# A change to a kernel

A Trainium2 kernel in Tile. Each change is traced through the code before it is run; then its result is given, and at the end why.

## The inputs

From the reference program:

~~~python
kernel_name = 'mk_sandwich_d1_jaxref_r8_a41854'
_drawn_inputs = setup_inputs
def setup_inputs(seed: int=0):
    np.random.seed(seed)
    _w = jnp.asarray
    def _L0_attn_setup():
        import jax, jax.numpy as jnp
        import numpy as np
        from jax import lax
        D_MODEL = 128
        STATE_DIM = 64
        BATCH = 4
        SEQ_LEN = 1024
        def _cayley_eigenvalues(a_params, n):
            half = n // 2
            a_full = jnp.zeros((n,), dtype=a_params.dtype)
            a_full = a_full.at[1:half + 1].set(a_params)
            a_full = a_full.at[half + 1:].set(-a_params[::-1][:n - half - 1])
            a_hat = jnp.fft.fft(a_full)
            omega = jnp.imag(a_hat)
            ones = jnp.ones_like(omega)
            num = lax.complex(ones, -omega)
            den = lax.complex(ones, omega)
            return num / den
        key = jax.random.key(seed)
        k1, k2, k3, k4 = jax.random.split(key, 4)
        u = jax.random.normal(k1, (BATCH, SEQ_LEN, D_MODEL), dtype=jnp.float32)
        a_params = jax.random.normal(k2, (STATE_DIM // 2,), dtype=jnp.float32) * 0.1
        B_w = jax.random.normal(k3, (STATE_DIM, D_MODEL), dtype=jnp.float32) / np.sqrt(D_MODEL)
        C_w = jax.random.normal(k4, (D_MODEL, STATE_DIM), dtype=jnp.float32) / np.sqrt(STATE_DIM)
        D = jnp.ones((D_MODEL,), dtype=jnp.float32)
        return {'u': u, 'a_params': a_params, 'B_w': B_w, 'C_w': C_w, 'D': D}
    _L0_attn_in = _L0_attn_setup()
    def _L0_ffn_setup():
        import jax, jax.numpy as jnp
        import numpy as np
        B, S, H = (2, 128, 128)
        E, F = (8, 512)
        GATE_TEMP = 0.1
        key = jax.random.key(seed)
        ks = jax.random.split(key, 6)
        s_h = 1.0 / np.sqrt(H)
        s_f = 1.0 / np.sqrt(F)
        return {'hidden_states': jax.random.normal(ks[0], (B, S, H), dtype=jnp.float32), 'w_router': jax.random.normal(ks[1], (H, E), dtype=jnp.float32) * s_h, 'w_gating': jax.random.normal(ks[2], (H, E), dtype=jnp.float32) * s_h, 'w_gate': jax.random.normal(ks[3], (E, H, F), dtype=jnp.float32) * s_h, 'w_up': jax.random.normal(ks[4], (E, H, F), dtype=jnp.float32) * s_h, 'w_down': jax.random.normal(ks[5], (E, F, H), dtype=jnp.float32) * s_f}
    _L0_ffn_in = _L0_ffn_setup()
    _d = {'L0_attn_u': _L0_attn_in['u'], 'L0_attn_a_params': _L0_attn_in['a_params'], 'L0_attn_B_w': _L0_attn_in['B_w'], 'L0_attn_C_w': _L0_attn_in['C_w'], 'L0_attn_D': _L0_attn_in['D'], 'L0_ffn_w_router': _L0_ffn_in['w_router'], 'L0_ffn_w_gating': _L0_ffn_in['w_gating'], 'L0_ffn_w_gate': _L0_ffn_in['w_gate'], 'L0_ffn_w_up': _L0_ffn_in['w_up'], 'L0_ffn_w_down': _L0_ffn_in['w_down']}
    _x0 = _d['L0_attn_u']
    _d['L0_attn_u'] = jax.random.normal(jax.random.fold_in(jax.random.key(seed), 1), (16, 512, 128), dtype=_x0.dtype)
    del _x0
    return _d
def setup_inputs(seed=0):
    import zlib
    import numpy as np
    out = dict(_drawn_inputs(seed))
    spreads = {'L0_attn_D': (1.0, 0.2)}
    factors = {}
    for name, (base, spread) in spreads.items():
        noise = np.random.default_rng([zlib.crc32(name.encode()), seed]).standard_normal(out[name].shape)
        drawn = base * np.exp(spread * noise) if base else spread * noise
        out[name] = jnp.asarray(drawn.astype(out[name].dtype))
    for name, factor in factors.items():
        out[name] = (out[name] * factor).astype(out[name].dtype)
    return out
~~~

## The kernel

This version passes the check below. Lines that stand in the diff are not repeated here, as marked.

~~~python
import math
from contextlib import ExitStack
import numpy as np
import concourse.bass as bass
import concourse.tile as tile
from concourse import mybir
from concourse._compat import with_exitstack
from concourse.masks import make_identity
F32 = mybir.dt.float32
F32R = mybir.dt.float32r
AF = mybir.ActivationFunctionType
ALU = mybir.AluOpType
AX = mybir.AxisListType
PSUM = bass.MemoryType.PSUM
DRAM = bass.MemoryType.DRAM
P = 128
T = 512
NT = T // P
D = 128
N = 64
E = 8
F = 512
NF = F // P
LAG = 3
LN_EPS = 1e-5
def sine_table():
    m = np.arange(N // 2)[:, None]
    j = (np.arange(2 * N) % N)[None, :]
    def sine(k):
        return np.where(k % (N // 2) == 0, 0.0, np.sin(2.0 * np.pi * (k % N) / N))
    return np.ascontiguousarray(-(sine(j * (m + 1)) + sine(j * m)).astype(np.float32))
# ... lines 32 to 42 stand in the diff
    ps_g = pool("ps_g", 2, space=PSUM)
    ps_u = pool("ps_u", 2, space=PSUM)
# ... lines 45 to 175 stand in the diff
                out=scr[:, :, q].rearrange("j k m -> k j m"),
# ... lines 177 to 318 stand in the diff
        mv, rs = ln_rstd(s6)
# ... lines 320 to 334 stand in the diff
    def up(n):
        b, e, fc = n // 32, n // 4 % 8, n % 4
# ... lines 337 to 423 stand in the diff
]
def kernel(**inputs):
    import concourse.bacc as _bacc
    from concourse.bass_utils import run_bass_kernel_spmd as _run
    nc = _bacc.Bacc("TRN2", target_bir_lowering=False, num_devices=1)
    arrays, args = {}, []
    for name in _INS + ["sines"]:
        a = np.ascontiguousarray(inputs[name]) if name in inputs else sine_table()
        arrays[f"in_{name}_dram"] = a
        args.append(
            nc.dram_tensor(f"in_{name}_dram", a.shape, mybir.dt.from_np(a.dtype), kind="ExternalInput").ap()
        )
    shape = tuple(inputs["L0_attn_u"].shape)
    args.append(nc.dram_tensor("out_0_dram", shape, F32, kind="ExternalOutput").ap())
    with tile.TileContext(nc) as tc:
        sandwich(tc, *args)
    r = _run(nc, [arrays], core_ids=[0])
    return r.results[0]["out_0_dram"]
~~~

## The check

Each version is built for the chip and then run in the instruction-level simulator with its race detector on. The run must end, and the outputs must be finite and agree with the reference within bounds. A version can fail by a data race, a semaphore race, a deadlock, NaN or inf, wrong values, a read of memory that it has not written, or a refusal by the build. The simulator fills memory that was never written with NaN and refuses most reads of bytes that still belong to an earlier tile. Tile gives a tile its slot at its first write; tiles of one tag take their slots in the order in which the code first writes them, while other ready work may be reordered; a deadlock over slots is found when the kernel is built.

## Change 1, to the kernel above

~~~diff
--- before.py
+++ after.py
@@ -32,11 +32,11 @@
 @with_exitstack
 def sandwich(ctx, tc, x, a_params, B_w, C_w, Dv, w_router, w_gating, w_gate, w_up, w_down, sines, out):
     nc = tc.nc
+    vec, act, pe, gp = nc.vector, nc.scalar, nc.tensor, nc.gpsimd
     NB = x.shape[0]
     pool = lambda name, bufs, **k: ctx.enter_context(tc.tile_pool(name=name, bufs=bufs, **k))
     const = pool("const", 1)
-    stage = pool("stage", 2)
-    fe2 = pool("fe2", 2)
+    fe = pool("fe", 1)
     small = pool("small", 3)
     hp = pool("h", 3)
     dram = pool("dram", 2, space=DRAM)
@@ -45,131 +45,147 @@
     ps_d = pool("ps_d", 2, space=PSUM)
     ps_f = pool("ps_f", 2, space=PSUM)
     ctx.enter_context(tc.manual_schedule())
+    def on_pe(b):
+        return b == 0 or b == NB - 1
     xts = {}
     def load_x(b):
-        xt = fe2.tile([P, NT, D], F32, name=f"xt{b}", tag="xt", bufs=2)
-        nc.sync.dma_start(out=xt, in_=x[b].rearrange("(c p) d -> p c d", p=P))
-        xts[b] = xt
+        xts[b] = fe.tile([P, NT, D], F32, name=f"xt{b}", tag="xt", bufs=2)
+        nc.sync.dma_start(out=xts[b], in_=x[b].rearrange("(c p) d -> p c d", p=P))
+    raw = {}
+    def load_w(e):
+        if e < 3:
+            gu = fe.tile([P, 2, T], F32, name=f"wgu{e}", tag="cwb", bufs=5)
+            ts = [gu[:, 0], gu[:, 1]]
+        else:
+            ts = [fe.tile([P, F], F32, name=f"w{k}{e}", tag="raw", bufs=4) for k in "gu"]
+        ts.append(fe.tile([P, F], F32, name=f"wd{e}", tag="raw", bufs=4))
+        nc.sync.dma_start(out=ts[0], in_=w_gate[e])
+        nc.sync.dma_start(out=ts[1], in_=w_up[e])
+        nc.sync.dma_start(
+            out=ts[2].rearrange("p (fc h) -> p fc h", fc=NF), in_=w_down[e].rearrange("(fc p) h -> p fc h", p=P)
+        )
+        raw[e] = ts
+    W = {}
+    def split_w(e, k, eng):
+        src = raw[e][k]
+        hi = const.tile([P, F], F32R, name=f"w{'gud'[k]}h{e}")
+        lo = const.tile([P, F], F32R, name=f"w{'gud'[k]}l{e}")
+        act.copy(hi, src)
+        eng.tensor_tensor(lo, src, hi.bitcast(F32), ALU.subtract)
+        W[k, e] = (hi, lo)
+    st = const.tile([N // 2, P], F32, name="st")
+    act.dma_start(out=st, in_=sines)
+    av = const.tile([N // 2, 1], F32, name="av")
+    act.dma_start(out=av, in_=a_params.unsqueeze(1))
     load_x(0)
-    st = const.tile([N // 2, P], F32, name="st")
-    nc.scalar.dma_start(out=st, in_=sines)
-    av = const.tile([N // 2, 1], F32, name="av")
-    nc.scalar.dma_start(out=av, in_=a_params.unsqueeze(1))
     bw = const.tile([P, D], F32, name="bw")
     cw2 = const.tile([D, 2, N], F32, name="cw2")
     for i in range(2):
-        nc.scalar.dma_start(out=bw[N * i : N * i + N], in_=B_w)
-        nc.scalar.dma_start(out=cw2[:, i], in_=C_w)
+        act.dma_start(out=bw[N * i : N * i + N], in_=B_w)
+        act.dma_start(out=cw2[:, i], in_=C_w)
     dbc = const.tile([P, D], F32, name="dbc")
-    nc.scalar.dma_start(out=dbc, in_=Dv.partition_broadcast(P))
+    act.dma_start(out=dbc, in_=Dv.partition_broadcast(P))
     wrg = const.tile([D, 2, E], F32, name="wrg")
-    nc.scalar.dma_start(out=wrg[:, 0], in_=w_router)
-    nc.scalar.dma_start(out=wrg[:, 1], in_=w_gating)
+    act.dma_start(out=wrg[:, 0], in_=w_router)
+    act.dma_start(out=wrg[:, 1], in_=w_gating)
+    for e in range(3):
+        load_w(e)
     ident = const.tile([P, P], F32, name="ident")
     make_identity(nc, ident)
     neghalf = const.tile([P, NT], F32, name="neghalf")
-    nc.gpsimd.memset(neghalf, -0.5)
+    gp.memset(neghalf, -0.5)
+    zero = const.tile([P, 1], F32, name="zero")
+    gp.memset(zero, 0.0)
     bases = const.tile([P, NT, 2, E], F32, name="bases")
-    nc.gpsimd.memset(bases[:, :, 0], math.e)
-    nc.gpsimd.memset(bases[:, :, 1], math.exp(10.0))
+    gp.memset(bases[:, :, 0], math.e)
+    gp.memset(bases[:, :, 1], math.exp(10.0))
     cwp = []
     for i in range(2):
         t = const.tile([P, NT, 32], F32, name=f"cwp{i}")
-        nc.gpsimd.memset(t, 0.0)
+        gp.memset(t, 0.0)
         cwp.append(t)
-    zero = const.tile([P, 1], F32, name="zero")
-    nc.gpsimd.memset(zero, 0.0)
-    raw = {}
-    def load_w(e):
-        ts = []
-        for nm, src in (("g", w_gate[e]), ("u", w_up[e])):
-            t = stage.tile([P, F], F32, name=f"w{nm}{e}", tag="raw", bufs=4)
-            nc.sync.dma_start(out=t, in_=src)
-            ts.append(t)
-        t = stage.tile([P, NF, D], F32, name=f"wd{e}", tag="raw", bufs=4)
-        nc.sync.dma_start(out=t, in_=w_down[e].rearrange("(fc p) h -> p fc h", p=P))
-        ts.append(t.rearrange("p fc h -> p (fc h)"))
-        raw[e] = ts
-    W = {}
-    def split_w(e, k):
-        nm = "gud"[k]
-        src = raw[e][k]
-        hi = const.tile([P, F], F32R, name=f"w{nm}h{e}")
-        lo = const.tile([P, F], F32R, name=f"w{nm}l{e}")
-        nc.scalar.copy(hi, src)
-        nc.gpsimd.tensor_tensor(lo, src, hi.bitcast(F32), ALU.subtract)
-        W[nm, e] = (hi, lo)
     tre = const.tile([P, T], F32, name="tre")
+    tim = fe.tile([P, T], F32, name="tim", tag="oo")
+    vec.memset(tre[:N, 0:1], 1.0)
+    vec.memset(tre[N:, 0:1], 0.0)
+    vec.memset(tim[:N, 0:1], 0.0)
+    vec.memset(tim[N:, 0:1], -1.0)
     def rotations():
-        tim = fe2.tile([P, T], F32, name="tim", tag="oo", bufs=1)
-        tmps = fe2.tile([P, T], F32, name="rtmp", tag="ob", bufs=1)
+        tmps = fe.tile([P, T], F32, name="rtmp", tag="ob")
         tmp, tm2 = tmps[:, : T // 2], tmps[:, T // 2 :]
         om = ps_f.tile([P, 1], F32, name="om", tag="f")
-        nc.tensor.matmul(om, st, av, start=True, stop=True)
-        v = nc.vector
-        nc.vector.memset(tre[:N, 0:1], 1.0)
-        nc.vector.memset(tre[N:, 0:1], 0.0)
-        nc.vector.memset(tim[:N, 0:1], 0.0)
-        nc.vector.memset(tim[N:, 0:1], -1.0)
+        pe.matmul(om, st, av, start=True, stop=True)
         oms = small.tile([P, 1], F32, name="oms", bufs=1)
-        v.tensor_copy(oms, om)
+        vec.tensor_copy(oms, om)
         den = small.tile([P, 1], F32, name="den", bufs=1)
-        v.tensor_scalar(den, oms, oms, 1.0, ALU.mult, ALU.add)
+        vec.tensor_scalar(den, oms, oms, 1.0, ALU.mult, ALU.add)
+        yield
         rd = small.tile([P, 1], F32, name="rd", bufs=1)
-        v.reciprocal(rd, den)
+        vec.reciprocal(rd, den)
+        yield
         z = small.tile([P, 2], F32, name="z0", tag="z", bufs=2)
-        v.tensor_scalar(z[:, 0:1], rd, 2.0, -1.0, ALU.mult, ALU.add)
-        v.scalar_tensor_tensor(z[:, 1:2], oms, -2.0, rd, ALU.mult, ALU.mult)
-        w = 1
+        vec.tensor_scalar(z[:, 0:1], rd, 2.0, -1.0, ALU.mult, ALU.add)
+        vec.scalar_tensor_tensor(z[:, 1:2], oms, -2.0, rd, ALU.mult, ALU.mult)
+        yield
+        w, k = 1, 0
         while w < T:
             zr, zi = z[:, 0:1], z[:, 1:2]
             last = 2 * w >= T
-            v.tensor_scalar(tmp[:, :w], tim[:, :w], zi, None, ALU.mult)
-            v.scalar_tensor_tensor(tre[:, w : 2 * w], tre[:, :w], zr, tmp[:, :w], ALU.mult, ALU.subtract)
             if not last:
-                v.tensor_scalar(tm2[:, :w], tim[:, :w], zr, None, ALU.mult)
-                v.scalar_tensor_tensor(tim[:, w : 2 * w], tre[:, :w], zi, tm2[:, :w], ALU.mult, ALU.add)
                 sq = small.tile([P, 2], F32, name="sq", bufs=2)
-                v.tensor_tensor(sq, z, z, ALU.mult)
-                zn = small.tile([P, 2], F32, name="zn", bufs=2)
-                v.tensor_tensor(zn[:, 0:1], sq[:, 0:1], sq[:, 1:2], ALU.subtract)
-                v.scalar_tensor_tensor(zn[:, 1:2], zr, 2.0, zi, ALU.mult, ALU.mult)
-                m = small.tile([P, 1], F32, name="m", bufs=2)
-                v.tensor_tensor(sq, zn, zn, ALU.mult)
-                v.tensor_tensor(m, sq[:, 0:1], sq[:, 1:2], ALU.add)
-                v.tensor_scalar(m, m, -0.5, 1.5, ALU.mult, ALU.add)
-                z = small.tile([P, 2], F32, name="z1", tag="z", bufs=2)
-                v.tensor_scalar(z, zn, m, None, ALU.mult)
-            w *= 2
+                zn = small.tile([P, 2], F32, name="zn", tag="z", bufs=2)
+                vec.tensor_tensor(sq, z, z, ALU.mult)
+                vec.scalar_tensor_tensor(zn[:, 1:2], zr, 2.0, zi, ALU.mult, ALU.mult)
+            vec.tensor_scalar(tmp[:, :w], tim[:, :w], zi, None, ALU.mult)
+            if not last:
+                vec.tensor_scalar(tm2[:, :w], tim[:, :w], zr, None, ALU.mult)
+                vec.tensor_tensor(zn[:, 0:1], sq[:, 0:1], sq[:, 1:2], ALU.subtract)
+            vec.scalar_tensor_tensor(tre[:, w : 2 * w], tre[:, :w], zr, tmp[:, :w], ALU.mult, ALU.subtract)
+            yield
+            if not last:
+                vec.scalar_tensor_tensor(tim[:, w : 2 * w], tre[:, :w], zi, tm2[:, :w], ALU.mult, ALU.add)
+                z = zn
+                if k % 3 == 2:
+                    sq = small.tile([P, 2], F32, name="sq", bufs=2)
+                    m = small.tile([P, 1], F32, name="m", bufs=1)
+                    vec.tensor_tensor(sq, z, z, ALU.mult)
+                    vec.tensor_tensor(m, sq[:, 0:1], sq[:, 1:2], ALU.add)
+                    vec.tensor_scalar(m, m, -0.5, 1.5, ALU.mult, ALU.add)
+                    z = small.tile([P, 2], F32, name="z1", tag="z", bufs=2)
+                    vec.tensor_scalar(z, zn, m, None, ALU.mult)
+                yield
+            w, k = 2 * w, k + 1
     bT = const.tile([D, P], F32, name="bT")
     cT = const.tile([P, D], F32, name="cT")
     def transposed_weights():
         pb = ps_f.tile([P, P], F32, name="pb", tag="f")
-        nc.tensor.transpose(pb, bw, ident)
-        nc.scalar.copy(bT, pb)
+        pe.transpose(pb, bw, ident)
+        act.copy(bT, pb)
         pc = ps_f.tile([P, P], F32, name="pc", tag="f")
-        nc.tensor.transpose(pc, cw2.rearrange("d i n -> d (i n)"), ident)
-        nc.scalar.copy(cT, pc)
+        pe.transpose(pc, cw2.rearrange("d i n -> d (i n)"), ident)
+        act.copy(cT, pc)
     def ln_stats(views):
         s6 = small.tile([P, NT, 6], F32, name="s6")
         for c in range(NT):
-            nc.vector.bn_stats(s6[:, c], views[c])
+            vec.bn_stats(s6[:, c], views[c])
         return s6
     def ln_rstd(s6):
         mv = small.tile([P, NT, 2], F32, name="mv")
         for c in range(NT):
-            nc.vector.bn_aggr(mv[:, c], s6[:, c])
+            vec.bn_aggr(mv[:, c], s6[:, c])
         ve = small.tile([P, NT], F32, name="ve")
-        nc.vector.tensor_scalar(ve, mv[:, :, 1], LN_EPS, None, ALU.add)
+        vec.tensor_scalar(ve, mv[:, :, 1], LN_EPS, None, ALU.add)
         rs = small.tile([P, NT], F32, name="rs")
-        nc.gpsimd.tensor_tensor(rs, ve, neghalf, ALU.pow)
+        gp.tensor_tensor(rs, ve, neghalf, ALU.pow)
         return mv, rs
     def ln_norm(outs, views, mv, rs):
         for c in range(NT):
-            nc.vector.tensor_scalar(outs[c], views[c], mv[:, c, 0:1], rs[:, c : c + 1], ALU.subtract, ALU.mult)
-    def to_features_write(src, name):
-        blk = fe2.tile([P, 4, NT, 32], F32, name=f"blk_{name}", tag="blk", bufs=1)
-        nc.vector.transpose(blk, src.rearrange("p c (j k) -> p j c k", j=4))
+            vec.tensor_scalar(outs[c], views[c], mv[:, c, 0:1], rs[:, c : c + 1], ALU.subtract, ALU.mult)
+    def tiles(t):
+        return [t[:, c] for c in range(NT)]
+    def features_write(src, name):
+        blk = fe.tile([P, 4, NT, 32], F32, name=f"blk_{name}", tag="blk")
+        vec.transpose(blk, src.rearrange("p c (j k) -> p j c k", j=4))
         scr = dram.tile([4, 32, 4, P], F32, name=f"scr_{name}", tag="scr", bufs=3)
         for q in range(4):
             nc.sync.dma_start(
@@ -177,142 +193,160 @@
                 in_=blk[32 * q : 32 * q + 32].rearrange("p j c k -> p j (c k)"),
             )
         return scr
-    def to_features_read(scr, name):
-        t = fe2.tile([D, T], F32, name=f"ft_{name}", tag="ft", bufs=1)
+    def features_read(scr, name):
+        t = fe.tile([D, T], F32, name=f"ft_{name}", tag="ft")
         nc.sync.dma_start(out=t, in_=scr.rearrange("j k q m -> (j k) (q m)"))
+        return t
+    def features_pe(src, name):
+        ps = ps_f.tile([D, T], F32, name=f"fp_{name}", tag="f")
+        for c in range(NT):
+            pe.transpose(ps[:, P * c : P * c + P], src[:, c], ident)
+        return ps
+    def features(src, name, direct):
+        if direct:
+            ps = features_pe(src, name)
+            yield
+            t = fe.tile([D, T], F32, name=f"ft_{name}", tag="ft")
+            act.copy(t, ps)
+            yield
+            return t
+        scr = features_write(src, name)
+        t = features_read(scr, name)
+        for _ in range(3):
+            yield
         return t
     blocks = {}
     def front(b):
         xt = xts[b]
-        if b + 1 < NB:
+        if 0 < b < NB - 1:
             load_x(b + 1)
-        s6 = ln_stats([xt[:, c] for c in range(NT)])
+        s6 = ln_stats(tiles(xt))
         yield
         mv, rs = ln_rstd(s6)
         yield
-        u = fe2.tile([P, NT, D], F32, name=f"u{b}", tag="u")
-        ln_norm([u[:, c] for c in range(NT)], [xt[:, c] for c in range(NT)], mv, rs)
-        yield
-        scr = to_features_write(u, f"u{b}")
-        uT = to_features_read(scr, f"u{b}")
-        du = fe2.tile([P, NT, D], F32, name=f"du{b}", tag="du", bufs=1)
-        nc.gpsimd.tensor_tensor(du, u, dbc.unsqueeze(1).broadcast_to([P, NT, D]), ALU.mult)
-        yield
-        yield
-        yield
+        u = fe.tile([P, NT, D], F32, name=f"u{b}", tag="u")
+        ln_norm(tiles(u), tiles(xt), mv, rs)
+        yield
+        du = fe.tile([P, NT, D], F32, name=f"du{b}", tag="du")
+        gp.tensor_tensor(du, u, dbc.unsqueeze(1).broadcast_to([P, NT, D]), ALU.mult)
+        uT = yield from features(u, f"u{b}", on_pe(b))
         bu = ps_f.tile([P, T], F32, name=f"bu{b}", tag="f")
-        nc.tensor.matmul(bu, bT, uT, start=True, stop=True)
-        yield
-        v = fe2.tile([P, T], F32, name=f"v{b}", tag="v", bufs=1)
-        tv = "p (c q i) -> p c q i"
-        nc.vector.tensor_tensor(
-            v.rearrange(tv, q=4, i=32),
-            bu.rearrange("p (q c i) -> p c q i", q=4, i=32),
-            tre.rearrange(tv, q=4, i=32),
-            ALU.mult,
-        )
-        yield
-        nc.vector.tensor_tensor_scan(v, v, zero.broadcast_to([P, T]), 0.0, ALU.add, ALU.add)
-        yield
-        nc.gpsimd.tensor_tensor(v, v, tre, ALU.mult)
+        pe.matmul(bu, bT, uT, start=True, stop=True)
+        yield
+        v = fe.tile([P, T], F32, name=f"v{b}", tag="v")
+        if on_pe(b):
+            vec.tensor_tensor(v, bu, tre, ALU.mult)
+        else:
+            tv = "p (c q i) -> p c q i"
+            vec.tensor_tensor(
+                v.rearrange(tv, q=4, i=32),
+                bu.rearrange("p (q c i) -> p c q i", q=4, i=32),
+                tre.rearrange(tv, q=4, i=32),
+                ALU.mult,
+            )
+        yield
+        vec.tensor_tensor_scan(v, v, zero.broadcast_to([P, T]), 0.0, ALU.add, ALU.add)
+        yield
+        (vec if b == 0 else gp).tensor_tensor(v, v, tre, ALU.mult)
         yield
         yp = ps_f.tile([P, NT, D], F32, name=f"yp{b}", tag="f")
         for c in range(NT):
-            nc.tensor.matmul(yp[:, c], v[:, P * c : P * c + P], cT, start=True, stop=True)
-        yield
-        y = du
-        nc.vector.tensor_tensor(y, yp, du, ALU.add)
-        yield
-        s6 = ln_stats([y[:, c] for c in range(NT)])
+            pe.matmul(yp[:, c], v[:, P * c : P * c + P], cT, start=True, stop=True)
+        yield
+        vec.tensor_tensor(du, yp, du, ALU.add)
+        yield
+        s6 = ln_stats(tiles(du))
         yield
         mv, rs = ln_rstd(s6)
         yield
-        yn = y
-        ln_norm([yn[:, c] for c in range(NT)], [y[:, c] for c in range(NT)], mv, rs)
-        yield
-        x2 = fe2.tile([P, NT, D], F32, name=f"x2{b}", tag="x2", bufs=2)
-        nc.gpsimd.tensor_tensor(x2, xt, yn, ALU.add)
-        yield
-        s6 = ln_stats([x2[:, c] for c in range(NT)])
+        ln_norm(tiles(du), tiles(du), mv, rs)
+        yield
+        x2 = fe.tile([P, NT, D], F32, name=f"x2{b}", tag="x2", bufs=2)
+        (vec if b == 0 else gp).tensor_tensor(x2, xt, du, ALU.add)
+        yield
+        s6 = ln_stats(tiles(x2))
         yield
         mv, rs = ln_rstd(s6)
         yield
-        xn = fe2.tile([P, NT, D], F32, name=f"xn{b}", tag="u")
-        ln_norm([xn[:, c] for c in range(NT)], [x2[:, c] for c in range(NT)], mv, rs)
-        yield
-        scr = to_features_write(xn, f"x{b}")
-        xT = to_features_read(scr, f"x{b}")
-        yield
-        yield
-        yield
-        xh = fe2.tile([D, T], F32R, name=f"xh{b}", tag="xh")
-        nc.scalar.copy(xh, xT)
-        lg = ps_f.tile([P, NT, 2, E], F32, name=f"lg{b}", tag="f")
-        for c in range(NT):
-            nc.tensor.matmul(lg[:, c], xT[:, P * c : P * c + P], wrg.rearrange("d g e -> d (g e)"), start=True, stop=True)
-        yield
-        xl = fe2.tile([D, T], F32R, name=f"xl{b}", tag="xl")
-        nc.vector.tensor_tensor(xl, xT, xh.bitcast(F32), ALU.subtract)
+        xn = fe.tile([P, NT, D], F32, name=f"xn{b}", tag="u")
+        ln_norm(tiles(xn), tiles(x2), mv, rs)
+        yield
+        xT = yield from features(xn, f"x{b}", on_pe(b))
+        xh = fe.tile([D, T], F32R, name=f"xh{b}", tag="xh", bufs=2)
+        act.copy(xh, xT)
+        yield
+        xl = fe.tile([D, T], F32R, name=f"xl{b}", tag="xl", bufs=2)
+        vec.tensor_tensor(xl, xT, xh.bitcast(F32), ALU.subtract)
+        blocks[b] = dict(xh=xh, xl=xl, x2=x2, xT=xT)
+    def route(b):
         G2 = NT * 2
-        lgv = lg.rearrange("p c g e -> p (c g) e")
-        mx = small.tile([P, G2], F32, name="mx")
-        nc.vector.tensor_reduce(mx, lgv, AX.X, ALU.max)
-        z = small.tile([P, G2, E], F32, name="lz")
-        nc.vector.tensor_tensor(z, lgv, mx.unsqueeze(2).broadcast_to([P, G2, E]), ALU.subtract)
-        ez = small.tile([P, G2, E], F32, name="ez")
-        nc.gpsimd.tensor_tensor(ez, bases.rearrange("p c g e -> p (c g) e"), z, ALU.pow)
-        yield
-        sm = small.tile([P, G2], F32, name="sm")
-        nc.vector.tensor_reduce(sm, ez, AX.X, ALU.add)
-        rc = small.tile([P, G2], F32, name="rc")
-        nc.vector.reciprocal(rc, sm)
-        pr = small.tile([P, NT, 2, E], F32, name="pr")
-        nc.vector.tensor_tensor(
-            pr.rearrange("p c g e -> p (c g) e"), ez, rc.unsqueeze(2).broadcast_to([P, G2, E]), ALU.mult
-        )
-        yield
-        cw0 = small.tile([P, NT, E], F32, name="cw0")
-        nc.vector.tensor_tensor(cw0, pr[:, :, 0], pr[:, :, 1], ALU.mult)
-        cs = small.tile([P, NT], F32, name="cs")
-        nc.vector.tensor_reduce(cs, cw0, AX.X, ALU.add)
-        nc.vector.tensor_scalar(cs, cs, 1e-9, None, ALU.add)
-        cr = small.tile([P, NT], F32, name="cr")
-        nc.vector.reciprocal(cr, cs)
+        xT = blocks[b]["xT"]
+        lg = ps_f.tile([P, G2, E], F32, name=f"lg{b}", tag="f")
+        for c in range(NT):
+            pe.matmul(
+                lg[:, 2 * c : 2 * c + 2], xT[:, P * c : P * c + P], wrg.rearrange("d g e -> d (g e)"),
+                start=True, stop=True,
+            )
+        yield
+        bc = lambda t, n: t.unsqueeze(2).broadcast_to([P, n, E])
+        mx = small.tile([P, G2], F32, name="mx", bufs=2)
+        vec.tensor_reduce(mx, lg, AX.X, ALU.max)
+        ez = small.tile([P, G2, E], F32, name="ez", bufs=2)
+        vec.tensor_tensor(ez, lg, bc(mx, G2), ALU.subtract)
+        if b == 0:
+            e4 = ez.rearrange("p (c g) e -> p c g e", g=2)
+            act.activation(e4[:, :, 0], e4[:, :, 0], AF.Exp)
+            act.activation(e4[:, :, 1], e4[:, :, 1], AF.Exp, scale=10.0)
+        else:
+            gp.tensor_tensor(ez, bases.rearrange("p c g e -> p (c g) e"), ez, ALU.pow)
+        for _ in range(1 if b == 0 else 6):
+            yield
+        sm = small.tile([P, G2], F32, name="sm", bufs=2)
+        vec.tensor_reduce(sm, ez, AX.X, ALU.add)
+        vec.reciprocal(sm, sm)
+        vec.tensor_tensor(ez, ez, bc(sm, G2), ALU.mult)
+        yield
+        pr = ez.rearrange("p (c g) e -> p c g e", g=2)
+        cw0 = small.tile([P, NT, E], F32, name="cw0", bufs=2)
+        vec.tensor_tensor(cw0, pr[:, :, 0], pr[:, :, 1], ALU.mult)
+        cs = small.tile([P, NT], F32, name="cs", bufs=2)
+        vec.tensor_reduce(cs, cw0, AX.X, ALU.add)
+        vec.tensor_scalar(cs, cs, 1e-9, None, ALU.add)
+        vec.reciprocal(cs, cs)
+        yield
         cwt = cwp[b % 2]
-        nc.vector.tensor_tensor(cwt[:, :, 0:E], cw0, cr.unsqueeze(2).broadcast_to([P, NT, E]), ALU.mult)
+        vec.tensor_tensor(cwt[:, :, 0:E], cw0, bc(cs, NT), ALU.mult)
         cwT = small.tile([P, NT, 32], F32, name="cwT", bufs=2)
-        nc.vector.transpose(cwT, cwt)
-        scw = dram.tile([32, 4, P], F32, name=f"scw{b}", tag="scw")
+        vec.transpose(cwT, cwt)
+        scw = dram.tile([E, 4, P], F32, name=f"scw{b}", tag="scw")
         for c in range(4):
             nc.sync.dma_start(
-                out=scw[0:E].rearrange("e q (c i) -> e q c i", i=32)[:, :, c], in_=cwT[32 * c : 32 * c + E]
+                out=scw.rearrange("e q (c i) -> e q c i", i=32)[:, :, c], in_=cwT[32 * c : 32 * c + E]
             )
         cwb = []
         for i in range(4):
-            t = fe2.tile([P, 2, T], F32, name=f"cwb{b}_{i}", tag="cwb", bufs=5)
+            t = fe.tile([P, 2, T], F32, name=f"cwb{b}_{i}", tag="cwb", bufs=5)
             nc.sync.dma_start(
                 out=t, in_=scw[2 * i : 2 * i + 2].rearrange("e q m -> e (q m)").partition_broadcast(P)
             )
             cwb.append(t)
-        blocks[b] = dict(xh=xh, xl=xl, cwb=cwb, x2=x2)
-        yield
+        blocks[b]["cwb"] = cwb
     def back(b, acc):
         x2 = blocks[b]["x2"]
         yield
-        ob = fe2.tile([P, 4, NT, 32], F32, name=f"ob{b}", tag="ob", bufs=1)
-        nc.vector.transpose(ob, acc.rearrange("p (q c i) -> p q c i", q=4, c=NT))
+        ob = fe.tile([P, 4, NT, 32], F32, name=f"ob{b}", tag="ob")
+        order = "p (c q i) -> p q c i" if on_pe(b) else "p (q c i) -> p q c i"
+        vec.transpose(ob, acc.rearrange(order, q=4, c=NT))
         scr = dram.tile([4, 32, 4, P], F32, name=f"sco{b}", tag="sco")
         for j in range(4):
             nc.sync.dma_start(
                 out=scr[:, :, j].rearrange("q i m -> i q m"),
                 in_=ob[32 * j : 32 * j + 32].rearrange("p q c k -> p q (c k)"),
             )
-        ot = fe2.tile([P, 4, NT, 32], F32, name=f"ot{b}", tag="ot", bufs=1)
+        ot = fe.tile([P, 4, NT, 32], F32, name=f"ot{b}", tag="ot")
         nc.sync.dma_start(out=ot.rearrange("p j c k -> p (j c k)"), in_=scr.rearrange("q i j m -> (q i) (j m)"))
-        yield
-        yield
-        yield
-        yield
+        for _ in range(4):
+            yield
         views = [ot[:, :, c] for c in range(NT)]
         s6 = ln_stats(views)
         yield
@@ -320,15 +354,36 @@
         yield
         ln_norm(views, views, mv, rs)
         yield
-        oo = fe2.tile([P, NT, D], F32, name=f"oo{b}", tag="oo", bufs=1)
+        oo = fe.tile([P, NT, D], F32, name=f"oo{b}", tag="oo")
         jk = lambda t: t.rearrange("p c (j k) -> p c j k", j=4)
-        nc.gpsimd.tensor_tensor(jk(oo), jk(x2), ot.rearrange("p j c k -> p c j k"), ALU.add)
+        gp.tensor_tensor(jk(oo), jk(x2), ot.rearrange("p j c k -> p c j k"), ALU.add)
         nc.sync.dma_start(out=out[b].rearrange("(c p) d -> p c d", p=P), in_=oo)
-        yield
-    def mm3(ps, wh, wl, mh, ml, first, last):
-        nc.tensor.matmul(ps, wh, mh, start=first, stop=False)
-        nc.tensor.matmul(ps, wl, mh, start=False, stop=False)
-        nc.tensor.matmul(ps, wh, ml, start=False, stop=last)
+    def finish(b, acc, ps, cw):
+        x2 = blocks[b]["x2"]
+        tp = ps_f.tile([P, NT, D], F32, name="tp", tag="f")
+        t = hp.tile([P, T], F32, name="ctl", tag="ct", bufs=2)
+        oo = fe.tile([P, NT, D], F32, name=f"oo{b}", tag="oo")
+        s6 = small.tile([P, NT, 6], F32, name="s6")
+        mv = small.tile([P, NT, 2], F32, name="mv")
+        rs = small.tile([P, NT], F32, name="rs")
+        for c in range(NT):
+            k = slice(P * c, P * c + P)
+            vec.tensor_tensor(t[:, k], ps[:, k], cw[:, k], ALU.mult)
+            vec.tensor_tensor(acc[:, k], acc[:, k], t[:, k], ALU.add)
+            pe.transpose(tp[:, c], acc[:, k], ident)
+        for c in range(NT):
+            vec.bn_stats(s6[:, c], tp[:, c])
+            vec.bn_aggr(mv[:, c], s6[:, c])
+            vec.tensor_scalar(mv[:, c, 1:2], mv[:, c, 1:2], LN_EPS, None, ALU.add)
+            gp.tensor_tensor(rs[:, c : c + 1], mv[:, c, 1:2], neghalf[:, 0:1], ALU.pow)
+        for c in range(NT):
+            vec.tensor_scalar(oo[:, c], tp[:, c], mv[:, c, 0:1], rs[:, c : c + 1], ALU.subtract, ALU.mult)
+            vec.tensor_tensor(oo[:, c], oo[:, c], x2[:, c], ALU.add)
+            (nc.sync if c % 2 else nc.scalar).dma_start(out=out[b, P * c : P * c + P], in_=oo[:, c])
+    def mm3(ps, w, cs, mh, ml, first, last):
+        pe.matmul(ps, w[0][:, cs], mh, start=first, stop=False)
+        pe.matmul(ps, w[1][:, cs], mh, start=False, stop=False)
+        pe.matmul(ps, w[0][:, cs], ml, start=False, stop=last)
     pend = {}
     accs = {}
     dps = {}
@@ -337,87 +392,108 @@
         B = blocks[b]
         cs = slice(128 * fc, 128 * fc + 128)
         g = ps_g.tile([P, T], F32, name=f"g{n}", tag="g")
-        mm3(g, W["g", e][0][:, cs], W["g", e][1][:, cs], B["xh"], B["xl"], True, True)
+        mm3(g, W[0, e], cs, B["xh"], B["xl"], True, True)
         u = ps_u.tile([P, T], F32, name=f"uu{n}", tag="u")
-        mm3(u, W["u", e][0][:, cs], W["u", e][1][:, cs], B["xh"], B["xl"], True, True)
+        mm3(u, W[1, e], cs, B["xh"], B["xl"], True, True)
         s = hp.tile([P, T], F32, name=f"sg{n}", tag="sg", bufs=2)
-        nc.scalar.activation(s, g, AF.Silu)
-        h = hp.tile([P, T], F32, name=f"hh{n}", tag="hh")
-        nc.vector.tensor_tensor(h, s, u, ALU.mult)
-        pend[n] = [h]
-    def split_h(n):
-        h = pend[n][0]
+        act.activation(s, g, AF.Silu)
+        pend[n] = s, u
+    def on_pool(n):
+        return n % 2 == 0 and n >= 32 and not 22 <= n % 32 < 30
+    def gate(n):
+        s, u = pend[n]
+        if on_pool(n):
+            h = hp.tile([P, T], F32, name=f"hh{n}", tag="hh", bufs=2)
+        else:
+            h = u
+        vec.tensor_tensor(h, s, u, ALU.mult)
+        pend[n] = h
+    def split_hi(n):
         hi = hp.tile([P, T], F32R, name=f"hi{n}", tag="hi", bufs=LAG + 1)
+        act.copy(hi, pend[n])
+        pend[n] = pend[n], hi
+    def split_lo(n):
+        h, hi = pend[n]
         lo = hp.tile([P, T], F32R, name=f"lo{n}", tag="lo", bufs=LAG + 1)
-        nc.scalar.copy(hi, h)
-        eng = nc.vector if n % 2 else nc.gpsimd
-        eng.tensor_tensor(lo, h, hi.bitcast(F32), ALU.subtract)
-        pend[n] = [hi, lo]
+        (gp if on_pool(n) else vec).tensor_tensor(lo, h, hi.bitcast(F32), ALU.subtract)
+        pend[n] = hi, lo
     def down(n):
         b, e, fc = n // 32, n // 4 % 8, n % 4
         if fc == 0:
             dps[b, e] = ps_d.tile([P, T], F32, name=f"d{n}", tag="d")
         cs = slice(128 * fc, 128 * fc + 128)
-        hi, lo = pend.pop(n)
-        mm3(dps[b, e], W["d", e][0][:, cs], W["d", e][1][:, cs], hi, lo, fc == 0, fc == NF - 1)
+        mm3(dps[b, e], W[2, e], cs, *pend.pop(n), fc == 0, fc == NF - 1)
     def combine(b, e):
         ps = dps.pop((b, e))
         cw = blocks[b]["cwb"][e // 2][:, e % 2]
         if e == 0:
-            accs[b] = fe2.tile([P, T], F32, name=f"acc{b}", tag="acc", bufs=1)
-            nc.vector.tensor_tensor(accs[b], ps, cw, ALU.mult)
+            accs[b] = fe.tile([P, T], F32, name=f"acc{b}", tag="acc")
+            vec.tensor_tensor(accs[b], ps, cw, ALU.mult)
+        elif b == NB - 1 and e == E - 1:
+            finish(b, accs.pop(b), ps, cw)
         else:
             t = hp.tile([P, T], F32, name=f"ct{b}_{e}", tag="ct", bufs=2)
-            nc.vector.tensor_tensor(t, ps, cw, ALU.mult)
-            nc.gpsimd.tensor_tensor(accs[b], accs[b], t, ALU.add)
-    for e in range(2):
-        load_w(e)
+            vec.tensor_tensor(t, ps, cw, ALU.mult)
+            gp.tensor_tensor(accs[b], accs[b], t, ALU.add)
+    def drive(g):
+        return next(g, 1) is not None
     transposed_weights()
-    f0 = front(0)
-    for _ in range(4):
-        next(f0)
-    rotations()
-    for i, _ in enumerate(f0):
-        if i < 3:
-            split_w(0, i)
-    load_w(2)
+    rot = rotations()
+    f = front(0)
+    splits = [(e, k) for e in range(3) for k in range(3)]
+    i = 0
+    while not drive(f):
+        i += 1
+        for _ in range(4):
+            drive(rot)
+        if i in (4, 6) or i >= 8:
+            if splits:
+                split_w(*splits.pop(0), gp)
+    for _ in rot:
+        pass
+    for s in splits:
+        split_w(*s, gp)
+    if NB > 1:
+        load_x(1)
+    load_w(3)
     total = NB * 32
     backs = []
-    f = None
-    for n in range(total + LAG + 1):
+    side = []
+    for n in range(total + LAG + 2):
         b, s = divmod(n, 32)
+        if 0 <= n - 1 < total:
+            split_hi(n - 1)
         if n < total:
             if s == 0:
-                f = front(b + 1) if b + 1 < NB else None
+                if b == 0:
+                    side.append(route(0))
+                if b + 1 < NB:
+                    f = front(b + 1)
+                    side.append(f)
             up(n)
         if 0 <= n - 1 < total:
-            split_h(n - 1)
+            split_lo(n - 1)
         m = n - LAG
         if 0 <= m < total:
             down(m)
         m -= 1
         if m >= 0 and m % 4 == 3:
             combine(m // 32, m // 4 % 8)
-            if m % 32 == 31:
-                backs.append(back(m // 32, accs.pop(m // 32)))
+            if m % 32 == 31 and m // 32 in accs:
+                side.append(back(m // 32, accs.pop(m // 32)))
+        if n < total:
+            for g in list(side):
+                if drive(g):
+                    side.remove(g)
+                    if g is f and b + 1 < NB:
+                        side.append(route(b + 1))
+            gate(n)
         if b == 0 and n < total:
-            e = n // 4 + 1
+            e = n // 4 + 3
             if e < E and n % 4 < 3:
-                split_w(e, n % 4)
-            elif n % 4 == 3 and e + 2 < E:
-                load_w(e + 2)
-        if f is not None:
-            if next(f, 1) is not None:
-                f = None
-        for g in list(backs):
-            if next(g, 1) is not None:
-                backs.remove(g)
-    for g in backs:
-        for _ in g:
-            pass
-    if f is not None:
-        for _ in f:
-            pass
+                split_w(e, n % 4, gp)
+            elif n % 4 == 3 and e + 1 < E:
+                load_w(e + 1)
 _INS = [
     "L0_attn_u", "L0_attn_a_params", "L0_attn_B_w", "L0_attn_C_w", "L0_attn_D",
     "L0_ffn_w_router", "L0_ffn_w_gating", "L0_ffn_w_gate", "L0_ffn_w_up", "L0_ffn_w_down",
~~~

### Trace

1. Hunks in order.
   - Setup: engine aliases; pools `stage`/`fe2` become `fe` with default bufs 1; `load_w` puts experts 0–2 in `cwb` slots; `split_w` is keyed `(k, e)`.
   - `rotations` becomes a generator with renormalisation every third squaring; `tim` is memset outside it.
   - `features` gets a PE path through `ps_f` for blocks 0 and 15; `front` is altered accordingly.
   - `route` is split from `front`; `ez`, `sm`, `cs` are updated in place; Exp runs on ACT for block 0; `scw` shrinks to `[E, 4, P]`.
   - `back` gets a second column order; `finish` is new for block 15.
   - `gate`, `split_hi`, `split_lo` replace `split_h`; `h` may be PSUM tile `u`.
   - The driver uses `side`, and the loop runs to `total + LAG + 2`.

2. Weights and their slots. `cwb` has 5 slots: wgu0–2 take 0–2. `raw` has 4: wd0–2 take 0–2. Is each slot freed in program order before reuse? `front(0)` yields 21 times on its PE path, and splits run at i = 4, 6, 8..21, which is 16 chances for 9 splits. `load_w(3)` follows: wg3 in slot 3, wu3 in wd0's, wd3 in wd1's, all already split. At n=3 `load_w(4)` takes wd2's, wg3's and wu3's slots, with expert 3 split at n=0,1,2. The last load is expert 7 at n=15, split at n=16–18, first used at n=28. Keys `W[0, e]`, `W[1, e]`, `W[2, e]` match `W[k, e]`.

3. `cwb` in steady state. `route(0)` allocates four at n=4: slots 3, 4, then wgu0's and wgu1's, already split. For an intermediate block, `front` yields 23 times (drives at s=0..23). `route` starts at s=24, yields 6 times around the pow, and ends at s=1 of its own block, writing four `cwb` tiles. Then only the previous block's `cwb_3` is live, until `combine(b, 7)` at s=3. One plus four equals `bufs=5`. The first reader is `combine(b, 0)` at n=32b+7, after s=1. Closed.

4. Is `tre` complete when `front(0)` reads it? The reader `vec.tensor_tensor(v, bu, tre, ALU.mult)` is in drive 7 of `f`, preceded by 6×4 = 24 drives of `rot`. `rotations` yields 3 + 8×2 + 1 = 20 times, and the last `tre` write (w=256) precedes yield 20. So all 512 columns are written first.

5. `z` slots in `rotations`, tag "z" bufs 2. z0 takes slot 0, zn slot 1. Iteration 1's zn takes slot 0 after iteration 0's `tim` update, z0's last reader. At k=2, z1 takes the slot of the old z, whose readers are already issued. Last: w=256 writes no zn. `z = zn` leaves `zr, zi` bound to the old views, used before that. Numerically, modulus error doubles per squaring, so three squarings give about 8 times rounding, then `m` (−0.5|z|²+1.5) restores it at k=2 and 5. That stays near 1e-6; phase error is as before.

6. Column orders. The DMA path's column (q, c, i) is token 128c+32q+i. The PE path writes `ps[:, P*c : P*c + P]`, natural order (c, q, i). For on_pe blocks `v` is multiplied without permutation, and `yp` uses natural chunks, matching `du`. In `route`, `scw[e, q, 32c+i]` receives the weight of partition 32c+i in chunk q, which is column 128q+32c+i in either order, so `cw` lines up with `xT`. Rows `E` of `scw` are exactly the ones written. `back(0)` uses "p (c q i) -> p q c i", feeding `ob` the same (q, c, i) axes. `finish` transposes natural chunks and adds natural `x2`. All agree.

7. PSUM `u` as `h`. `vec.tensor_tensor(h, s, u, ALU.mult)` has one PSUM input and fp32 output; the Trainium skill allows VectorE one PSUM tensor input and 4-byte writes. `split_lo` sends only `on_pool(n)` tiles to GpSimd, and those are `hh` tiles in SBUF. Slots: `up(n)` reuses `u(n-2)`'s bank; its last reader `split_lo(n-2)` was issued in iteration n−1. At n=512 `split_hi(511)` and `split_lo(511)` still run; `down(511)` comes at n=514. `sg` (2), `hh` (2) and `hi`/`lo` (4) are consumed in time: hi(n) is made at n+1 and read at n+3.

8. `ps_f`, 2 banks. Prologue order is pb, pc, om, fp_u0, bu, yp, fp_x0, each consumed before the second successor's first write. lg0 at n=0 is read at n=1; front(1)'s `bu` comes at n=6. Later lg is written at s=24 after its front ended. Four pools of two one-bank tiles give eight banks. `lg[:, 2 * c : 2 * c + 2]` is [128, 2, 8], as many elements as the 16-wide moving operand.

9. Other single-buffer tiles in `fe`. `ft_x{b+1}` is read by lg at s=24, the next `ft_u` comes at s=3. For block 0, `route(0)` precedes front(1) in `side`. `u`/`xn` share one slot: `du` and the features step read `u` before `xn` is written. `acc`: back's transpose at s=4, next first write at s=7. `x2{b}` ends at s=11, its slot is rewritten at s=15. `oo`/`tim` and `ob`/`rtmp`: the rotation ends in the prologue. `xt`: `load_x(1)` is explicit, fronts 1..14 load 2..15. No first write precedes the release of its slot on any of these.

10. Route arithmetic. Block 0: Exp with scale 1 and 10 on max-subtracted logits equals powers of e and exp(10). In-place `sm`, `cs`, `ez` updates are elementwise. `cwt` columns above E were zeroed by `gp.memset(t, 0.0)` before the transpose.

11. `finish`. `combine(15, 7)` occurs at m=511, n=515, inside range(517). `accs.pop(b)` removes the entry, so no `back` is appended. Could four transposes into one bank disturb each other? Nothing accumulates there, and a transpose's flag clears bits, not data, per the Trainium skill. GpSimd touches only `mv`, `neghalf` and `rs`, in SBUF. `oo15` follows back(14), which ended at n=491. Output slices cover 4×128 tokens.

12. Space. `fe` drops one `u` slot and hp one `hh`; `raw` and `cwb` counts are unchanged, and small tiles drop some names. There is no growth that threatens the limit. Names `stage` and `fe2` have no remaining user in the printed lines.

13. Forecast: no fault met. The riskiest new access is the read of `tre` in `front(0)`, closed by `for _ in range(4): drive(rot)` giving 24 drives against 20 needed; next is `cwb` reuse, closed by exactly five slots. The version should pass.

Verdict before the run: it passes the check (chance of passing: 88 in 100).

### Result

The version passed the check.

## Why change 1 passed

A near version read memory that it had not written, or went out of bounds:

~~~text
RuntimeError: Attempt to read data for sbuf tensor tre_131 (id: 25) accessed memory that's partially uninitialized
~~~

From that version to this one:

~~~diff
--- before.py
+++ after.py
@@ -445,5 +445,5 @@
     while not drive(f):
         i += 1
-        for _ in range(3):
+        for _ in range(4):
             drive(rot)
         if i in (4, 6) or i >= 8:
~~~

The place that could most easily have broken is the prologue, where two generators are interleaved by hand. `front(0)` reads all of `tre` in `vec.tensor_tensor(v, bu, tre, ALU.mult)`, after its sixth yield, so in its seventh drive. Six loop bodies precede that drive.

`rotations` yields three times before its loop, twice in each of the eight trips with `w` from 1 to 128, and once at `w` = 256. The last write, columns 256 to 511, therefore falls in drive 20.

With `for _ in range(4):`, 6 × 4 = 24 drives come first, so every column is written earlier in program order. With `range(3)` only 18 come first. Drive 18 is the `w` = 128 trip, so columns 0 to 255 are written and 256 to 511 are not. That agrees with the message, "sbuf tensor tre_131 ... partially uninitialized". The message does not name the reading instruction; the `v` multiply is the likely one, being the first read of the full `tre`.

The deciding rule comes from the check and the message: a read issued before the write of its bytes finds unwritten memory. The counts come from the code. The later `for _ in rot: pass` only drains what is left and comes too late for this read. Neither version was run on a chip.

The trace in hindsight. Step 4 decided it: 24 drives against 20 needed, which recounts correctly and is exactly the margin the near version loses.

Step 8 is false for one block: "later lg is written at s=24". `front(15)` takes the PE path with 21 yields, ends at s=21, and `route(15)` writes `lg` at s=22. Step 9 repeats this in "read by lg at s=24", and its "rewritten at s=15" for `x2` is s=14 for block 15. That is still after s=11. Its "the next `ft_u` comes at s=3" is s=4 for block 15, where the PE path writes `ft` in drive 5; that is still after the `lg` read.

Step 3 covers only block 0 and intermediate blocks. `route(15)` ends at s=31, after `combine(14, 6)` in the same iteration, so one live `cwb` tile plus four still fits five slots.

The pass settles slot order and space at the build, and column order in the simulator.

To carry over. When one generator fills a table while another, driven in the same loop, reads it, count the producer's drives before the consumer's first full read against the drive holding the producer's last write. A drain after the loop does not help that read.
